# Language-conditioned residual block with decaying traces, gates and layer normalisation

A Trainium2 kernel in raw Bass, and a series of changes to it. Each change is traced through the code, then its result is given.

The kernel works through 16 tiles of 512 tokens. `run_slots` unrolls the first and last slots and loops over the rest in pairs, and each slot joins the end of the previous tile, the body of the current one and the start of the next. TensorE multiplies and transposes into PSUM banks taken in a fixed order, ScalarE applies activations and copies, VectorE does normalisation, scans and elementwise products, GpSimd adds and takes powers, and SyncE moves data by DMA. Many products run on operands split into a high and a low part, which keeps precision. All order between engines, and much of it within VectorE, comes from explicit semaphores, most of whose cumulative counts per tile are computed by `upto`.

## The inputs

The reference program's inputs, by name, type and shape:

~~~text
x: float32 [8, 1024, 512]
itok_B_0_8: int32 [8]
condB_tauraws: float32 [8]
cond_256: float32 [8, 128]
condB_bn2: float32 [8]
cond_1024: float32 [8, 512]
L0_cond_W1: float32 [10, 512, 128]
L0_cond_b1: float32 [10, 128]
L0_cond_W2: float32 [10, 128, 512]
L0_cond_b2: float32 [10, 512]
L0_cond_gamma: float32 [10, 512]
L0_cond_beta: float32 [10, 512]
L1_cond_tau_ctx: float32 []
L1_cond_Wg: float32 [512, 1024]
L1_cond_bg: float32 [512]
L1_cond_Wn1: float32 [128, 512]
L1_cond_bn1: float32 [128]
L1_cond_Wsoma: float32 [512, 512]
L1_cond_bsoma: float32 [512]
L1_cond_Wtemp: float32 [512, 512]
L1_cond_btemp: float32 [512]
L1_cond_Wout: float32 [512, 512]
L1_cond_gamma: float32 [512]
L1_cond_beta: float32 [512]
~~~

## The kernel

This version passes the check below. Parts that the changes do not touch are left out, as marked.

~~~python
import concourse.bass as bass
from concourse import mybir
from contextlib import ExitStack
P = 128
BATCHES, SEQ, C = 8, 1024, 512
A = 128
D = 8
LANGS = 10
TOK = 512
TILES = BATCHES * SEQ // TOK
NB = TOK // P
NC = C // P
L = 32
NI = P // L
NQ = 4
NH = D // NQ
SPANS = TOK // L
LEVELS = 10
EPS = 1e-5
HC = C // 2
PIECES = NB * NH * 2
AT_DBITS = 0
AT_DMASK = AT_DBITS + 5 * L
AT_QBITS = AT_DMASK + L
AT_QMASK = AT_QBITS + 5 * 32
AT_TBITS = AT_QMASK + 32
AT_RBITS = AT_TBITS + 5 * L
AT_IMASK = AT_RBITS + 5
BITS = AT_IMASK + NI
AL_JD, AL_Q, AL_ROW, AL_CTX = 0, 1, 3, 11
ALS = 12
def cond_resid_kernel(nc, x, xc, ids, w1, w2, b1, b2, g0, be0, wg, wn1, wsoma, wtemp, wout, wn2,
                      bg, g1, be1, cols, taus, bn2, blend, eye, bits, out):
    F = mybir.dt.float32
    R = mybir.dt.float32r
    ALU = mybir.AluOpType
    ACT = mybir.ActivationFunctionType
    AX = mybir.AxisListType
    out_tiles = out.rearrange("b (h t) c -> (b h) t c", t=TOK)
    ctx = ExitStack()
    with ctx:
        def sb(name, shape, dt=F):
            return ctx.enter_context(nc.sbuf_tensor(name, shape, dt))
        def bank(name):
            return ctx.enter_context(nc.psum_tensor(name, [P, 512], F))
        def sem(name):
            return ctx.enter_context(nc.semaphore(name))
# ... lines 48 to 83 left out
        U = sb("U", [P, 4, NI, HC])
# ... lines 85 to 88 left out
        V = [sb(f"V_{n}", [P, C]) for n in range(2)]
# ... lines 90 to 97 left out
        g_dram = nc.dram_tensor("g_spans", [2, P, C], F, kind="Internal").ap()
        x1_dram = nc.dram_tensor("x1_tiles", [2, P, NB * C], F, kind="Internal").ap()
# ... lines 100 to 123 left out
        stored = sem("stored")
        names = {"h": 1, "temp": 4, "n1": 1, "soma": 4, "trx": 4, "tt": 4, "out": 4, "y": 4, "wg": 4,
                 "m": 1, "mrep": 1, "S": 2, "Uused": PIECES // 2, "T": 4}
        full = {n: sem(f"{n}_full") for n in names}
        blend_spread = sem("blend_spread")
        split_hi = sem("split_hi")
        h_ready, gate_ready, h1_ready, soma_ready = sem("h_ready"), sem("gate_ready"), sem("h1_ready"), sem("soma_ready")
        msig_ready, sig_ready, x1hi_ready = sem("msig_ready"), sem("sig_ready"), sem("x1hi_ready")
        T_ready, thi_ready, out_copied, emahi_ready = sem("T_ready"), sem("thi_ready"), sem("out_copied"), sem("emahi_ready")
        setup_exp = sem("setup_exp")
        split_lo = [sem(f"split_lo{n}") for n in range(5)]
        setup_step = sem("setup_step")
        blend_ready = sem("blend_ready")
        tables_ready = sem("tables_ready")
        sg_ready, ln1_step, res_ready = sem("sg_ready"), sem("ln1_step"), sem("res_ready")
        y_ready, ln0_step, x1_ready = sem("y_ready"), sem("ln0_step"), sem("x1_ready")
        m_pre, m_ready, Bm_ready, mrep_ready, A_ready = sem("m_pre"), sem("m_ready"), sem("Bm_ready"), sem("mrep_ready"), sem("A_ready")
        pre_ready, g_ready, U_ready, V_ready = sem("pre_ready"), sem("g_ready"), sem("U_ready"), sem("V_ready")
        ema_ready, last_kept, emalo_ready = sem("ema_ready"), sem("last_kept"), sem("emalo_ready")
        x1lo_ready, tlo_ready = sem("x1lo_ready"), sem("tlo_ready")
        half_ready = sem("half_ready")
        rstd0_ready, rstd1_ready = sem("rstd0_ready"), sem("rstd1_ready")
        whole_ready, xb2_ready, xbeta_ready, x1b_ready = sem("whole_ready"), sem("xb2_ready"), sem("xbeta_ready"), sem("x1b_ready")
        def upto(per_tile, tile, j):
            return tile * per_tile + (j + 1)
        def run_slots(eng, slot, first=-1):
            pairs = (TILES - 2) // 2
            for k in range(first, 1):
                slot(k, k & 1, False, k >= 0, True, (k - 1) // 2)
            if first < 1:
                with eng.Fori(0, pairs) as r:
                    slot(r * 2 + 1, 1, True, True, True, r)
                    slot(r * 2 + 2, 0, True, True, True, r)
            for k in range(2 * pairs + 1, TILES + 1):
                slot(k, k & 1, True, k < TILES, k + 1 < TILES, (k - 1) // 2)
        chan_order = [("trx", 0, 0), ("trx", 0, 1), ("trx", 0, 2), ("temp", -1, 0), ("trx", 0, 3), ("temp", -1, 1), ("temp", -1, 2),
                      ("temp", -1, 3), ("h", 1, 0), ("n1", 0, 0), ("soma", 0, 0), ("soma", 0, 1), ("tt", 0, 0),
                      ("soma", 0, 2), ("tt", 0, 1), ("tt", 0, 2), ("soma", 0, 3), ("tt", 0, 3)]
        tok_order = [item for b in range(4) for item in (("out", -1, b), ("y", 1, b))] + [("wg", 0, b) for b in range(4)]
        tok_order_first = [("y", 1, b) for b in range(4)] + [("wg", 0, b) for b in range(4)]
        read_by = {"h": h_ready, "temp": sg_ready, "n1": h1_ready, "soma": soma_ready, "trx": x1lo_ready,
                   "tt": tlo_ready, "out": out_copied, "y": y_ready, "wg": pre_ready}
        def tok_order_of(k):
            return tok_order_first if isinstance(k, int) and k <= 0 else tok_order
        def bank_of(order, banks, name, j):
            at = [n for n, (s, _, i) in enumerate(order) if (s, i) == (name, j)][0]
            return banks[at % len(banks)]
# ... lines 171 to 188 left out
        def _(sp):
            def load_language(batch):
                one = sp.value_load(lang[0:1, bass.ds(batch, 1)], min_val=0, max_val=LANGS - 1)
                sp.dma_start(W1[:, :, :], w1[bass.ds(one, 1)].rearrange("a (n p) m -> p (a n) m", p=P)).then_inc(ld_lang, 16)
                sp.dma_start(W2[:, :], w2[bass.ds(one, 1)].rearrange("a p m -> p (a m)")).then_inc(ld_lang, 16)
                sp.dma_start(b1_col[:, :], b1[bass.ds(one, 1)].rearrange("a (p m) -> p (a m)", p=P)).then_inc(ld_lang, 16)
                for row, src in ((b2_row, b2), (gamma0_row, g0), (beta0_row, be0)):
                    sp.dma_start(row[:, :], src[bass.ds(one, 1)].to_broadcast([P, C])).then_inc(ld_lang, 16)
            def load_split(n, src, dst):
                sp.dma_start(dst, src.rearrange("(n p) m -> p n m", p=P)).then_inc(ld_split[n], 16)
            def load_x(tile):
                sp.dma_start(x_t[:, :, :], x[bass.ds(tile, 1)].rearrange("a (n p) c -> p (a n) c", p=P)).then_inc(ld_x, 16)
            def load_xT(tile):
                sp.dma_start(xT[:, :, :], xc[bass.ds(tile, 1)].rearrange("a (n p) t -> p (a n) t", p=P)).then_inc(ld_xT, 16)
# ... lines 203 to 220 left out
            def second_loads():
                sp.wait_ge(full["h"], 1)
                load_xT(1)
                sp.wait_ge(split_lo[1], 1)
                load_split(3, wg[C:2 * C], stage[0])
                sp.wait_ge(split_lo[2], 1)
                load_split(4, wtemp, stage[1])
                sp.wait_ge(x1_ready, NB)
                load_x(1)
                sp.dma_start(Wout[:, :, :], wout.rearrange("(n p) m -> p n m", p=P)).then_inc(ld_wout, 16)
                sp.dma_start(x1_dram[0], x1[0][:, :, :].rearrange("p b c -> p (b c)")).then_inc(x1_stored, 16)
            def slot(k, odd, has_prev, has_cur, has_next, r):
                if not has_prev:
                    second_loads()
                elif has_next:
                    if odd:
                        load_language(r + 1)
                    sp.wait_ge(U_ready, upto(PIECES, k - 1, 3 * PIECES // 4 - 1))
                    load_x(k + 1)
                    sp.wait_ge(U_ready, upto(PIECES, k - 1, PIECES - 1))
                    load_xT(k + 1)
                if has_prev:
                    if has_next:
                        sp.wait_ge(full["h"], upto(1, k + 1, 0))
                    else:
                        sp.wait_ge(U_ready, upto(PIECES, k - 1, PIECES - 1))
                    sp.dma_start(x1_back[:, :, :].rearrange("p b c -> p (b c)"), x1_dram[odd ^ 1]).then_inc(ld_back, 16)
                def store_result():
                    for b in range(NB):
                        sp.wait_ge(res_ready, upto(4, k - 1, b))
                        sp.dma_start(out_tiles[bass.ds(k - 1, 1), b * P:(b + 1) * P, :].rearrange("a p c -> p (a c)"),
                                     res[:, b, :]).then_inc(stored, 16)
                if not has_cur:
                    store_result()
                if has_cur:
                    for b in range(NB):
                        if b == 1 and has_prev:
                            store_result()
                        sp.wait_ge(g_ready, upto(4, k, b))
                        sp.dma_start(g_dram[b % 2], g[:, b % 2, :]).then_inc(g_stored, 16)
                        sp.wait_ge(g_stored, 16 * upto(4, k, b))
                        for q in range(NQ):
                            sp.dma_start(grep[b % 2][q * L:(q + 1) * L, :, :],
                                         g_dram[b % 2].rearrange("(i s) c -> s i c", s=L)).then_inc(grep_in[b % 2], 16)
                if has_next:
                    sp.wait_ge(x1_stored, 16 * upto(1, k, 0))
                    sp.dma_start(x1_dram[odd ^ 1], x1[odd ^ 1][:, :, :].rearrange("p b c -> p (b c)")).then_inc(x1_stored, 16)
            first_loads()
            run_slots(sp, slot, first=0)
# ... lines 270 to 272 left out
        def _(pool):
            nc.gpsimd.memset(minus_half, -0.5).then_inc(half_ready, 1)
            pool.wait_ge(half_ready, 1)
            def split(n, stage_n, hi, lo):
                pool.wait_ge(split_hi, n + 1)
                nc.gpsimd.tensor_tensor(lo, stage[stage_n], hi.bitcast(F), ALU.subtract).then_inc(split_lo[n], 1)
            def slot(k, odd, has_prev, has_cur, has_next, r):
                if has_cur:
                    for n in range(NC):
                        if n == 0:
                            if has_prev:
                                pool.wait_ge(full["Uused"], upto(PIECES // 2, k - 1, PIECES // 2 - 1))
                            pool.wait_ge(x1lo_ready, upto(4, k, NB - 1))
                        if n == 0 and not has_prev:
                            pool.wait_ge(blend_spread, 1)
                        nc.gpsimd.tensor_tensor(ema[:, n, :], x1T[0][:, n, :].bitcast(F), x1T[1][:, n, :].bitcast(F),
                                                ALU.add).then_inc(whole_ready, 1)
                if has_next:
                    pool.wait_ge(ld_x, 16 * upto(1, k + 1, 0))
                    if odd:
                        pool.wait_ge(ld_lang, 96 * (r + 2))
                    for b in range(NB):
                        if has_prev:
                            pool.wait_ge(g_ready, upto(4, k - 1, b))
                            if b == 0:
                                pool.wait_ge(x1_stored, 16 * upto(1, k - 1, 0))
                        nc.gpsimd.tensor_tensor(x1[odd ^ 1][:, b, :], x_t[:, b, :], b2_row[:, :], ALU.add).then_inc(xb2_ready, 1)
                    for b in range(NB):
                        pool.wait_ge(xb2_ready, upto(4, k + 1, b))
                        nc.gpsimd.tensor_tensor(x_t[:, b, :], x_t[:, b, :], beta0_row[:, :], ALU.add).then_inc(xbeta_ready, 1)
                if has_prev:
                    pool.wait_ge(ld_back, 16 * upto(1, k - 1, 0))
                    if isinstance(k, int):
                        pool.wait_ge(ld_rows, 16 * 4)
                    for b in range(NB):
                        nc.gpsimd.tensor_tensor(x1_back[:, b, :], x1_back[:, b, :], beta1_row[:, :], ALU.add).then_inc(x1b_ready, 1)
                    pool.wait_ge(ln1_step, upto(13, k - 1, 8))
                    nc.gpsimd.tensor_tensor(rstd1, rstd1, minus_half, ALU.pow).then_inc(rstd1_ready, 1)
                if has_next:
                    if not has_cur:
                        split(1, 0, Wsoma[0][:, :, :], Wsoma[1][:, :, :])
                    pool.wait_ge(ln0_step, upto(13, k + 1, 8))
                    nc.gpsimd.tensor_tensor(rstd0, rstd0, minus_half, ALU.pow).then_inc(rstd0_ready, 1)
            slot(-1, 1, False, False, True, -1)
            split(2, 1, Wg[0][:, 0:NC, :], Wg[1][:, 0:NC, :])
            run_slots(pool, slot, first=0)
        @block.scalar
        def _(act):
            def split(n, stage_n, dst):
                act.wait_ge(ld_split[n], 16)
                nc.scalar.activation(dst, stage[stage_n], ACT.Identity).then_inc(split_hi, 1)
            def slot(k, odd, has_prev, has_cur, has_next, r):
                def high(name, b, dst, ready):
                    act.wait_ge(full[name], upto(4, k, b))
                    nc.scalar.activation(dst[0][:, :, b * P:(b + 1) * P],
                                         bank_of(chan_order, chan, name, b)[:, :].rearrange("p (n t) -> p n t", n=NC),
                                         ACT.Identity).then_inc(ready, 1)
                def soma_gelu(e):
                    act.wait_ge(full["soma"], upto(4, k, e))
                    nc.scalar.activation(soma[:, e, :], bank_of(chan_order, chan, "soma", e)[:, :], ACT.Gelu,
                                         bias=col[:, 1 + e:2 + e]).then_inc(soma_ready, 1)
# ... lines 334 to 336 left out
                for e in range(NC):
                    if has_prev:
                        ps = bank_of(chan_order, chan, "temp", e)
                        act.wait_ge(full["temp"], upto(4, k - 1, e))
                        nc.scalar.activation(ps[:, :], ps[:, :], ACT.Sigmoid, bias=col[:, 5 + e:6 + e]).then_inc(gate_ready, 1)
                    if has_cur and e == 0:
                        high("trx", 3, x1T, x1hi_ready)
                if has_next:
                    act.wait_ge(full["h"], upto(1, k + 1, 0))
                    nc.scalar.activation(hid[:, :], bank_of(chan_order, chan, "h", 0)[:, :], ACT.Relu,
                                         bias=b1_col[:, :]).then_inc(h_ready, 1)
                if has_cur:
                    for n in range(NC):
                        act.wait_ge(ema_ready, upto(4, k, n))
                        nc.scalar.activation(seq[0][:, n, :], ema[:, n, :], ACT.Identity).then_inc(emahi_ready, 1)
                if has_prev:
                    for b in range(NB):
                        act.wait_ge(full["out"], upto(4, k - 1, b))
                        nc.scalar.activation(res[:, b, :], bank_of(tok_order_of(k), tokp, "out", b)[:, :],
                                             ACT.Identity).then_inc(out_copied, 1)
                if has_cur:
                    if not has_prev:
                        split(3, 0, Wg[0][:, NC:2 * NC, :])
                    act.wait_ge(full["n1"], upto(1, k, 0))
                    nc.scalar.activation(hid[:, :], bank_of(chan_order, chan, "n1", 0)[:, :], ACT.Gelu,
                                         bias=col[:, 0:1]).then_inc(h1_ready, 1)
                    if not has_prev:
                        act.wait_ge(split_lo[3], 1)
                    soma_gelu(0)
                    act.wait_ge(m_pre, upto(1, k, 0))
                    nc.scalar.activation(m_nat, m_nat, ACT.Sigmoid).then_inc(msig_ready, 1)
                def open_gate(b):
                    act.wait_ge(pre_ready, upto(4, k, b))
                    nc.scalar.activation(g[:, b % 2, :], g[:, b % 2, :], ACT.Sigmoid).then_inc(sig_ready, 1)
                def trace(b):
                    act.wait_ge(full["T"], upto(4, k, b))
                    nc.scalar.activation(T_sb[b % 2][:, :], Tp[b % 2][:, :], ACT.Identity).then_inc(T_ready, 1)
                if has_cur:
                    for b in range(3):
                        open_gate(b)
                        if b == 0 and not has_prev:
                            split(4, 1, Wtemp[0][:, :, :])
                    trace(0)
                    open_gate(3)
                    trace(1)
                    soma_gelu(1)
                    high("tt", 0, seq, thi_ready)
                    trace(2)
                    soma_gelu(2)
                    high("tt", 1, seq, thi_ready)
                    high("tt", 2, seq, thi_ready)
                    trace(3)
                    soma_gelu(3)
                    high("tt", 3, seq, thi_ready)
            act.wait_ge(ld_small, 96)
            nc.scalar.activation(alpha[:, 0, :], alpha[:, 0, :], ACT.Exp).then_inc(setup_exp, 1)
            act.wait_ge(blend_ready, 1)
            nc.scalar.activation(blend_c, blend_c, ACT.Exp).then_inc(setup_exp, 1)
            act.wait_ge(blend_spread, 1)
            for hh in range(NH):
                nc.scalar.activation(w_qs[:, hh, :], Tp[hh][:, :], ACT.Identity)
            nc.scalar.activation(w_jd[:, :], smp[:, :], ACT.Identity).then_inc(setup_exp, 1)
            slot(-1, 1, False, False, True, -1)
            split(0, 2, Wn1[0][:, :, :])
# ... lines 401 to 404 left out
        def _(dve):
            steps = [0]
            def link(ins):
                steps[0] += 1
                ins.then_inc(setup_step, 1)
                dve.wait_ge(setup_step, steps[0])
            V_ = nc.vector
            def split(n, stage_n, dst):
                dve.wait_ge(split_hi, n + 1)
                V_.tensor_tensor(dst[1], stage[stage_n], dst[0].bitcast(F), ALU.subtract).then_inc(split_lo[n], 1)
            def power(dst, at, level, column):
                for n in range(5):
                    bit = con[:, at + 32 * n:at + 32 * (n + 1)]
                    a = alpha_1[:, level + n, column:column + 1]
                    link(V_.tensor_scalar(dst if n == 0 else factor, bit, a, 1.0, ALU.mult, ALU.add))
                    if n:
                        link(V_.tensor_tensor(dst, dst, factor, ALU.mult))
# ... lines 422 to 441 left out
            def decay_tables():
# ... lines 443 to 460 left out
                V_.tensor_tensor(Rpow[:, :, :], power_s.unsqueeze(1).to_broadcast([P, NI, D]),
                                 con[:, AT_IMASK:AT_IMASK + NI].unsqueeze(2).to_broadcast([P, NI, D]),
                                 ALU.mult).then_inc(tables_ready, 1)
                dve.wait_ge(tables_ready, 1)
            def slot(k, odd, has_prev, has_cur, has_next, r):
                new = x1[odd ^ 1]
                def low(name, b, dst, hi_ready, ready):
                    dve.wait_ge(hi_ready, upto(4, k, b))
                    at = slice(b * P, (b + 1) * P)
                    V_.tensor_tensor(dst[1][:, :, at], bank_of(chan_order, chan, name, b)[:, :].rearrange("p (n t) -> p n t", n=NC),
                                     dst[0][:, :, at].bitcast(F), ALU.subtract).then_inc(ready, 1)
                def context(n):
                    if odd and n == 0:
                        dve.wait_ge(last_kept, upto(1, k - 1, 0))
                    dve.wait_ge(whole_ready, upto(4, k, n))
                    V_.tensor_tensor_scan(ema[:, n, :], alpha_ctx[:, 0:1].to_broadcast([P, TOK]), ema[:, n, :],
                                          ema_last[:, n:n + 1] if odd else 0.0, ALU.mult, ALU.add).then_inc(ema_ready, 1)
                if has_cur:
                    for b in range(3):
                        low("trx", b, x1T, x1hi_ready, x1lo_ready)
                for e in range(NC):
                    if has_prev:
                        dve.wait_ge(gate_ready, upto(4, k - 1, e))
                        V_.tensor_tensor(soma[:, e, :], bank_of(chan_order, chan, "temp", e)[:, :], soma[:, e, :],
                                         ALU.mult).then_inc(sg_ready, 1)
                    if has_cur:
                        if e == 0:
# ... lines 488 to 492 left out
                if has_cur:
                    context(NC - 1)
                    for n in range(NC):
                        dve.wait_ge(emahi_ready, upto(4, k, n))
                        V_.tensor_tensor(seq[1][:, n, :], ema[:, n, :], seq[0][:, n, :].bitcast(F), ALU.subtract).then_inc(emalo_ready, 1)
                    V_.tensor_copy(ema_last, ema[:, :, TOK - 1]).then_inc(last_kept, 1)
                def input_statistics(b):
                    dve.wait_ge(y_ready, upto(4, k + 1, b))
                    V_.bn_stats(stats0[odd][:, b, :], new[:, b, :]).then_inc(ln0_step, 1)
                for b in range(NB):
                    if has_prev:
                        dve.wait_ge(out_copied, upto(4, k - 1, b))
                        V_.bn_stats(stats1[odd][:, b, :], res[:, b, :]).then_inc(ln1_step, 1)
                    if has_next:
                        dve.wait_ge(full["y"], upto(4, k + 1, b))
                        dve.wait_ge(xb2_ready, upto(4, k + 1, b))
                        V_.tensor_tensor(new[:, b, :], bank_of(tok_order_of(k), tokp, "y", b)[:, :], new[:, b, :],
                                         ALU.add).then_inc(y_ready, 1)
                        if b:
                            if b == NB - 1 and has_prev:
                                dve.wait_ge(ln1_step, upto(13, k - 1, NB - 1))
                            input_statistics(b - 1)
                if has_next:
# ... lines 516 to 518 left out
                if has_prev:
                    for b in range(NB):
                        if isinstance(k, int):
                            dve.wait_ge(ln1_step, upto(13, k - 1, b))
                        V_.bn_aggr(mv1[:, b, :], stats1[odd][:, b, :]).then_inc(ln1_step, 1)
                    dve.wait_ge(ln1_step, upto(13, k - 1, 7))
                    V_.tensor_scalar(rstd1, mv1[:, :, 1], EPS, None, ALU.add).then_inc(ln1_step, 1)
                    for b in range(NB):
                        if b == NB - 1 and has_next:
                            dve.wait_ge(ln0_step, upto(13, k + 1, NB - 1))
                        V_.scalar_tensor_tensor(res[:, b, :], res[:, b, :], mv1[:, b, 0:1], gamma1_row[:, :],
                                                ALU.subtract, ALU.mult).then_inc(ln1_step, 1)
                if has_next:
                    for b in range(NB):
                        if isinstance(k, int):
                            dve.wait_ge(ln0_step, upto(13, k + 1, b))
                        V_.bn_aggr(mv0[:, b, :], stats0[odd][:, b, :]).then_inc(ln0_step, 1)
                    dve.wait_ge(ln0_step, upto(13, k + 1, 7))
                    V_.tensor_scalar(rstd0, mv0[:, :, 1], EPS, None, ALU.add).then_inc(ln0_step, 1)
                if has_cur:
                    dve.wait_ge(full["m"], upto(1, k, 0))
                    V_.tensor_tensor(m_nat, smp[:, 0:NB * D].rearrange("p (b d) -> p b d", b=NB),
                                     bn2_row[:, :].unsqueeze(1).to_broadcast([P, NB, D]), ALU.add).then_inc(m_pre, 1)
                def result():
                    dve.wait_ge(rstd1_ready, upto(1, k - 1, 0))
                    for b in range(NB):
                        dve.wait_ge(ln1_step, upto(13, k - 1, 9 + b))
                        dve.wait_ge(x1b_ready, upto(4, k - 1, b))
                        V_.scalar_tensor_tensor(res[:, b, :], res[:, b, :], rstd1[:, b:b + 1], x1_back[:, b, :],
                                                ALU.mult, ALU.add).then_inc(res_ready, 1)
                if has_prev and not has_cur:
                    result()
                if has_cur:
                    dve.wait_ge(msig_ready, upto(1, k, 0))
                    V_.tensor_scalar(m_nat, m_nat, 0.5, None, ALU.add).then_inc(m_ready, 1)
                if has_next:
                    for b in range(NB):
                        V_.scalar_tensor_tensor(new[:, b, :], new[:, b, :], mv0[:, b, 0:1], gamma0_row[:, :],
                                                ALU.subtract, ALU.mult).then_inc(ln0_step, 1)
                def input_normed():
                    dve.wait_ge(rstd0_ready, upto(1, k + 1, 0))
                    for b in range(NB):
                        dve.wait_ge(ln0_step, upto(13, k + 1, 9 + b))
                        dve.wait_ge(xbeta_ready, upto(4, k + 1, b))
                        V_.scalar_tensor_tensor(new[:, b, :], new[:, b, :], rstd0[:, b:b + 1], x_t[:, b, :],
                                                ALU.mult, ALU.add).then_inc(x1_ready, 1)
                if has_next:
                    input_normed()
                if has_cur:
                    dve.wait_ge(m_ready, upto(1, k, 0))
                    V_.tensor_tensor(Bm[:, :, :, :], m_nat.unsqueeze(2).to_broadcast([P, NB, NI, D]),
                                     Rpow[:, :, :].unsqueeze(1).to_broadcast([P, NB, NI, D]), ALU.mult).then_inc(Bm_ready, 1)
                    def products(b, hh):
                        for c in range(2):
                            n = 4 * b + 2 * hh + c
                            if hh == 0 and c == 0:
                                dve.wait_ge(grep_in[b % 2], 64 * upto(2, k, b // 2))
                            if c == 0 and b == 0:
                                if has_prev and hh == 1:
                                    dve.wait_ge(stored, 16 * upto(4, k - 1, NB - 1))
                            elif c == 0:
                                dve.wait_ge(full["Uused"], upto(PIECES // 2, k, n // 2 - 2))
                            at = slice(c * HC, (c + 1) * HC)
                            V_.tensor_tensor(U[:, (n + 2) % 4, :, :], grep[b % 2][:, :, at],
                                             w_qs[:, hh, at].unsqueeze(1).to_broadcast([P, NI, HC]), ALU.mult).then_inc(U_ready, 1)
                    def gate_logits(b):
                        dve.wait_ge(full["wg"], upto(4, k, b))
                        if b == 2:
                            dve.wait_ge(full["S"], upto(2, k, 0))
                        V_.tensor_tensor(g[:, b % 2, :], bank_of(tok_order_of(k), tokp, "wg", b)[:, :], bg_row[:, :],
                                         ALU.add).then_inc(pre_ready, 1)
                    def gated(b):
                        dve.wait_ge(sig_ready, upto(4, k, b))
                        V_.tensor_tensor(g[:, b % 2, :], g[:, b % 2, :], x1[odd][:, b, :], ALU.mult).then_inc(g_ready, 1)
                    def span_states(half):
                        rows = slice(half * 64, half * 64 + 64)
                        dve.wait_ge(full["S"], upto(2, k, half))
                        V_.tensor_tensor(V[odd][rows, :], smp[rows, :], w_jd[rows, :], ALU.mult).then_inc(V_ready, 1)
                    if not has_prev:
                        dve.wait_ge(ld_rows, 16 * 4)
                    gate_logits(0)
                    dve.wait_ge(full["mrep"], upto(1, k, 0))
                    V_.tensor_copy(m_rep.rearrange("p (b i) h -> p b i h", b=NB),
                                   smp[:, 32:32 + NI * NB * NH].rearrange("p (i b h) -> p b i h", i=NI, b=NB)).then_inc(mrep_ready, 1)
                    gated(0)
                    if has_prev:
                        result()
                    else:
                        split(4, 1, [w[:, :, :] for w in Wtemp])
                        dve.wait_ge(setup_exp, 3)
                    dve.wait_ge(mrep_ready, upto(1, k, 0))
                    V_.tensor_tensor(Arep[:, :, :, :],
                                     m_rep.unsqueeze(3).to_broadcast([P, NB * NI, NH, L]),
                                     Dpow[:, :, :].unsqueeze(1).to_broadcast([P, NB * NI, NH, L]),
                                     ALU.mult).then_inc(A_ready, 1)
                    gate_logits(1)
                    gated(1)
                    products(0, 0)
                    gate_logits(2)
                    products(0, 1)
                    gated(2)
                    span_states(0)
                    products(1, 0)
                    products(1, 1)
                    gate_logits(3)
                    gated(3)
                    products(2, 0)
                    span_states(1)
                    products(2, 1)
                    low("tt", 0, seq, thi_ready, tlo_ready)
                    products(3, 0)
                    products(3, 1)
                    low("tt", 1, seq, thi_ready, tlo_ready)
                    low("tt", 2, seq, thi_ready, tlo_ready)
                    low("tt", 3, seq, thi_ready, tlo_ready)
# ... lines 634 to 638 left out
        def _(pe):
            def product(dst, lhsT, rhs, steps, signal):
                for n in range(steps):
                    last = nc.tensor.matmul(dst, lhsT(n), rhs(n), start=(n == 0), stop=(n == steps - 1))
                last.then_inc(full[signal], 1)
            def split_product(dst, lhsT, rhs, steps, first=True, final=True):
                for n in range(steps):
                    for m, (a, b) in enumerate(((0, 0), (0, 1), (1, 0))):
                        last = nc.tensor.matmul(dst, lhsT(a, n), rhs(b, n), start=(first and n == 0 and m == 0),
                                                stop=(final and n == steps - 1 and m == 2))
                return last
            def slot(k, odd, has_prev, has_cur, has_next, r):
                def chan_bank(name, j):
                    wait_bank(pe, chan_order, chan, k, name, j)
                    return bank_of(chan_order, chan, name, j)
                def tok_bank(name, j):
                    wait_bank(pe, tok_order_of(k), tokp, k, name, j)
                    return bank_of(tok_order_of(k), tokp, name, j)
                def x1_by_channels(b):
                    ps = chan_bank("trx", b)
                    pe.wait_ge(x1_ready, upto(4, k, b))
                    for n in range(NC):
                        last = nc.tensor.transpose(ps[:, n * P:(n + 1) * P], x1[odd][:, b, n * P:(n + 1) * P], ident[:, :])
                    last.then_inc(full["trx"], 1)
                def temporal_gate(e):
                    ps = chan_bank("temp", e)
                    if e == 0:
                        pe.wait_ge(tlo_ready, upto(4, k - 1, NB - 1))
                        if isinstance(k, int):
                            pe.wait_ge(split_lo[4], 1)
                    at = slice(e * P, (e + 1) * P)
                    split_product(ps[:, :], lambda a, n: Wtemp[a][:, n, at], lambda a, n: seq[a][:, n, :],
                                  NC).then_inc(full["temp"], 1)
                def soma_of(e):
                    ps = chan_bank("soma", e)
                    at = slice(e * P, (e + 1) * P)
                    split_product(ps[:, :], lambda a, n: Wsoma[a][:, n, at], lambda a, n: x1T[a][:, n, :],
                                  NC).then_inc(full["soma"], 1)
                if has_cur:
                    for b in range(3):
# ... lines 679 to 690 left out
                for b in range(NB):
                    if has_prev:
                        if b == 0:
                            pe.wait_ge(sg_ready, upto(4, k - 1, NC - 1))
                            if isinstance(k, int):
                                pe.wait_ge(ld_wout, 16)
# ... lines 697 to 726 left out
                def value_gate(b, part):
                    ps = tok_bank("wg", b) if part == 0 else bank_of(tok_order_of(k), tokp, "wg", b)
                    src, at = (x1T, seq)[part], slice(b * P, (b + 1) * P)
                    last = split_product(ps[:, :], lambda a, n: src[a][:, n, at], lambda a, n: Wg[a][:, part * NC + n, :],
                                         NC, first=part == 0, final=part == 1)
                    if part:
                        last.then_inc(full["wg"], 1)
                def spread_modulation():
                    pe.wait_ge(m_ready, upto(1, k, 0))
                    for i in range(NI):
                        for q in range(NQ):
                            last = nc.tensor.matmul(smp[q * L:(q + 1) * L, 32 + 8 * i:40 + 8 * i], ident[:, i * L:(i + 1) * L],
                                                    U[:, 3, NI - 1, q:NB * D:NQ], start=True, stop=True)
                    last.then_inc(full["mrep"], 1)
                def span_states(half):
                    pe.wait_ge(g_ready, upto(4, k, 2 * half + 1))
                    if half == 0:
                        pe.wait_ge(Bm_ready, upto(1, k, 0))
                        pe.wait_ge(mrep_ready, upto(1, k, 0))
                    for b in (2 * half, 2 * half + 1):
                        last = nc.tensor.matmul(smp[b * 32:(b + 1) * 32, :], Bm[:, b, :, :].rearrange("p i d -> p (i d)"),
                                                g[:, b % 2, :], start=True, stop=True)
                    last.then_inc(full["S"], 1)
                def within_spans(b, hh):
                    if b == 0 and hh == 0:
                        pe.wait_ge(A_ready, upto(1, k, 0))
                    if hh == 0:
                        if b >= 2 or has_prev:
                            pe.wait_ge(T_ready, upto(4, k, b - 2))
                        elif b == 0:
                            pe.wait_ge(setup_exp, 3)
                    for c in range(2):
                        n = 4 * b + 2 * hh + c
                        pe.wait_ge(U_ready, upto(PIECES, k, n))
                        at = slice(c * HC, (c + 1) * HC)
                        for i in range(NI):
                            last = nc.tensor.matmul(Tp[b % 2][i * L:(i + 1) * L, at], Arep[:, b * NI + i, hh, :],
                                                    U[:, (n + 2) % 4, i, :], start=(hh == 0 and c == 0), stop=False)
                    last.then_inc(full["Uused"], 1)
                def from_before(b):
                    if b == 0 and not has_prev:
                        pe.wait_ge(tables_ready, 1)
                    pe.wait_ge(V_ready, upto(2, k, b // 2))
                    rows = slice(0, 64 * (b // 2 + 1))
                    if odd:
                        nc.tensor.matmul(Tp[b % 2][:, :], Epow[:, NB + b, :], V[0][:, :], start=False, stop=False)
                    nc.tensor.matmul(Tp[b % 2][:, :], Epow[rows, b, :], V[odd][rows, :],
                                     start=False, stop=True).then_inc(full["T"], 1)
                def trace_by_channels(b):
                    ps = chan_bank("tt", b)
                    pe.wait_ge(T_ready, upto(4, k, b))
                    for n in range(NC):
                        last = nc.tensor.transpose(ps[:, n * P:(n + 1) * P], T_sb[b % 2][:, n * P:(n + 1) * P], ident[:, :])
                    last.then_inc(full["tt"], 1)
                if has_cur:
                    value_gate(0, 0)
# ... lines 783 to 797 left out
                    span_states(1)
                    soma_of(1)
                    within_spans(2, 0)
                    trace_by_channels(0)
                    within_spans(2, 1)
                    from_before(2)
                    soma_of(2)
                    trace_by_channels(1)
                    within_spans(3, 0)
                    trace_by_channels(2)
                    within_spans(3, 1)
                    from_before(3)
                    soma_of(3)
                    trace_by_channels(3)
            pe.wait_ge(ld_small, 96)
            pe.wait_ge(blend_ready, 2)
            for n in range(NC):
                at = slice(n * P, (n + 1) * P)
                for hh in range(NH):
                    nc.tensor.transpose(Tp[hh][:, at], blend_x[:, hh, n, :], ident[:, :])
                last = nc.tensor.transpose(smp[:, at], blend_x[:, 2, n, :], ident[:, :])
            last.then_inc(blend_spread, 1)
            run_slots(pe, slot)
# ... lines 821 to 825 left out
    def bits(at, n):
        n = np.clip(n, 0, 31)
        for k in range(5):
            con[:, at + 32 * k:at + 32 * (k + 1)] = (n >> k) & 1
# ... lines 830 to 840 left out
def kernel(x, itok_B_0_8, condB_tauraws, cond_256, condB_bn2, cond_1024, L0_cond_W1, L0_cond_b1, L0_cond_W2,
# ... lines 842 to 870 left out
    args = {n: nc.dram_tensor(f"in_{n}", a.shape, mybir.dt.from_np(a.dtype), kind="ExternalInput").ap()
            for n, a in arrays.items()}
    out = nc.dram_tensor("out", (BATCHES, SEQ, C), mybir.dt.float32, kind="ExternalOutput").ap()
# ... lines 874 to 877 left out
~~~

## The check

Each version is built for the chip and then run in the instruction-level simulator with its race detector on. The run must end, and the outputs must be finite and agree with the reference within bounds. A version can fail by a data race (a PSUM bank conflict among them), a semaphore race, a deadlock, NaN or inf, wrong values, a read of memory that it has not written, or a refusal by the build. The simulator fills memory that was never written with NaN and refuses most reads of bytes that still belong to an earlier tile.

## Change 1, to the kernel above

~~~diff
--- before.py
+++ after.py
@@ -562,6 +562,9 @@
                         dve.wait_ge(xbeta_ready, upto(4, k + 1, b))
                         V_.scalar_tensor_tensor(new[:, b, :], new[:, b, :], rstd0[:, b:b + 1], x_t[:, b, :],
                                                 ALU.mult, ALU.add).then_inc(x1_ready, 1)
+                if has_cur:
+                    dve.wait_ge(msig_ready, upto(1, k, 0))
+                    V_.tensor_scalar(m_nat, m_nat, 0.5, None, ALU.add).then_inc(m_ready, 1)
                 if has_next:
                     input_normed()
                 if has_cur:
~~~

The change adds to the vector engine's slot, just before `input_normed()`, a second copy of the block that waits on `msig_ready`, adds 0.5 to `m_nat` and increments `m_ready`. Two things are to be checked: whether `m_nat` holds the sigmoid plus 0.5 when `Bm` and `spread_modulation` read it, and whether the count of `m_ready` per tile matches the waits on `upto(1, k, 0)`.

In slot 0 both copies are issued. The first waits for `msig_ready` at 1, rewrites `m_nat` as itself plus 0.5 and increments `m_ready`. Four `scalar_tensor_tensor` instructions on `new` follow without a wait. The second copy waits for the same count of `msig_ready`, already met, which reports only ScalarE's sigmoid. Nothing there waits for `m_ready`, so the second copy reads `m_nat`, the part of `U` that PE reads as `U[:, 3, NI - 1, q:NB * D:NQ]`, with no order after the first copy's write. The Trainium skill, in "VectorE: DVE Perf Modes", says that the flush between VectorE instructions does not make a same-engine read after a write safe, and that AWS's compiler too takes it to need a semaphore. In tile 15 `has_next` is false and the copies stand back to back.

`m_ready` gains 2 per tile against waits for k + 1. In slot 0 the first copy alone satisfies `spread_modulation`, and `m_nat` ends at the sigmoid plus 1.0. That second fault needs the second copy's write. Its unordered read comes before the write, so the race in `U` is met first.

Verdict: it fails with a data race.

Result: the version failed with a data race.

~~~text
RaceCondition: Single-core race (core 0)
READ(U) without proper synchronization with prior op WRITE(U) which is DVE instruction #132, but this READ is only synchronized with DVE instructions through #131.
Prior Instruction I-1262 : DVE TensorScalarPtr wait:S[msig_ready]>=1 out=[dt.float32@U_set+3840:[[4096, 128], [1, 32]]] in=[dt.float32@U_set+3840:[[4096, 128], [1, 32]], 0.5] op0=AluOpType.add reverse0=False op1=AluOpType.bypass reverse1=False apply_transpose=False is_tensor_scalar_addr=False is_scalar_tensor_tensor=False is_tensor_tensor_scan=False negate_second_output=False  update:S[m_ready]++1
[cut]
~~~

## Change 2, to the kernel above

~~~diff
--- before.py
+++ after.py
@@ -130,12 +130,13 @@
         h_ready, gate_ready, h1_ready, soma_ready = sem("h_ready"), sem("gate_ready"), sem("h1_ready"), sem("soma_ready")
         msig_ready, sig_ready, x1hi_ready = sem("msig_ready"), sem("sig_ready"), sem("x1hi_ready")
         T_ready, thi_ready, out_copied, emahi_ready = sem("T_ready"), sem("thi_ready"), sem("out_copied"), sem("emahi_ready")
+        scaled_ready = sem("scaled_ready")
         setup_exp = sem("setup_exp")
         split_lo = [sem(f"split_lo{n}") for n in range(5)]
         setup_step = sem("setup_step")
         blend_ready = sem("blend_ready")
         tables_ready = sem("tables_ready")
-        sg_ready, ln1_step, res_ready = sem("sg_ready"), sem("ln1_step"), sem("res_ready")
+        sg_ready, ln1_step = sem("sg_ready"), sem("ln1_step")
         y_ready, ln0_step, x1_ready = sem("y_ready"), sem("ln0_step"), sem("x1_ready")
         m_pre, m_ready, Bm_ready, mrep_ready, A_ready = sem("m_pre"), sem("m_ready"), sem("Bm_ready"), sem("mrep_ready"), sem("A_ready")
         pre_ready, g_ready, U_ready, V_ready = sem("pre_ready"), sem("g_ready"), sem("U_ready"), sem("V_ready")
@@ -143,6 +144,7 @@
         x1lo_ready, tlo_ready = sem("x1lo_ready"), sem("tlo_ready")
         half_ready = sem("half_ready")
         rstd0_ready, rstd1_ready = sem("rstd0_ready"), sem("rstd1_ready")
+        res_ready = sem("res_ready")
         whole_ready, xb2_ready, xbeta_ready, x1b_ready = sem("whole_ready"), sem("xb2_ready"), sem("xbeta_ready"), sem("x1b_ready")
         def upto(per_tile, tile, j):
             return tile * per_tile + (j + 1)
@@ -313,6 +315,11 @@
                         split(1, 0, Wsoma[0][:, :, :], Wsoma[1][:, :, :])
                     pool.wait_ge(ln0_step, upto(13, k + 1, 8))
                     nc.gpsimd.tensor_tensor(rstd0, rstd0, minus_half, ALU.pow).then_inc(rstd0_ready, 1)
+                if has_prev:
+                    for b in range(NB):
+                        pool.wait_ge(scaled_ready, upto(4, k - 1, b))
+                        pool.wait_ge(x1b_ready, upto(4, k - 1, b))
+                        nc.gpsimd.tensor_tensor(res[:, b, :], res[:, b, :], x1_back[:, b, :], ALU.add).then_inc(res_ready, 1)
             slot(-1, 1, False, False, True, -1)
             split(2, 1, Wg[0][:, 0:NC, :], Wg[1][:, 0:NC, :])
             run_slots(pool, slot, first=0)
@@ -365,6 +372,11 @@
                     soma_gelu(0)
                     act.wait_ge(m_pre, upto(1, k, 0))
                     nc.scalar.activation(m_nat, m_nat, ACT.Sigmoid).then_inc(msig_ready, 1)
+                if has_prev:
+                    act.wait_ge(rstd1_ready, upto(1, k - 1, 0))
+                    for b in range(NB):
+                        act.wait_ge(ln1_step, upto(13, k - 1, 9 + b))
+                        nc.scalar.activation(res[:, b, :], res[:, b, :], ACT.Identity, scale=rstd1[:, b:b + 1]).then_inc(scaled_ready, 1)
                 def open_gate(b):
                     act.wait_ge(pre_ready, upto(4, k, b))
                     nc.scalar.activation(g[:, b % 2, :], g[:, b % 2, :], ACT.Sigmoid).then_inc(sig_ready, 1)
@@ -539,18 +551,6 @@
                     dve.wait_ge(full["m"], upto(1, k, 0))
                     V_.tensor_tensor(m_nat, smp[:, 0:NB * D].rearrange("p (b d) -> p b d", b=NB),
                                      bn2_row[:, :].unsqueeze(1).to_broadcast([P, NB, D]), ALU.add).then_inc(m_pre, 1)
-                def result():
-                    dve.wait_ge(rstd1_ready, upto(1, k - 1, 0))
-                    for b in range(NB):
-                        dve.wait_ge(ln1_step, upto(13, k - 1, 9 + b))
-                        dve.wait_ge(x1b_ready, upto(4, k - 1, b))
-                        V_.scalar_tensor_tensor(res[:, b, :], res[:, b, :], rstd1[:, b:b + 1], x1_back[:, b, :],
-                                                ALU.mult, ALU.add).then_inc(res_ready, 1)
-                if has_prev and not has_cur:
-                    result()
-                if has_cur:
-                    dve.wait_ge(msig_ready, upto(1, k, 0))
-                    V_.tensor_scalar(m_nat, m_nat, 0.5, None, ALU.add).then_inc(m_ready, 1)
                 if has_next:
                     for b in range(NB):
                         V_.scalar_tensor_tensor(new[:, b, :], new[:, b, :], mv0[:, b, 0:1], gamma0_row[:, :],
@@ -562,6 +562,9 @@
                         dve.wait_ge(xbeta_ready, upto(4, k + 1, b))
                         V_.scalar_tensor_tensor(new[:, b, :], new[:, b, :], rstd0[:, b:b + 1], x_t[:, b, :],
                                                 ALU.mult, ALU.add).then_inc(x1_ready, 1)
+                if has_cur:
+                    dve.wait_ge(msig_ready, upto(1, k, 0))
+                    V_.tensor_scalar(m_nat, m_nat, 0.5, None, ALU.add).then_inc(m_ready, 1)
                 if has_next:
                     input_normed()
                 if has_cur:
@@ -601,9 +604,7 @@
                     V_.tensor_copy(m_rep.rearrange("p (b i) h -> p b i h", b=NB),
                                    smp[:, 32:32 + NI * NB * NH].rearrange("p (i b h) -> p b i h", i=NI, b=NB)).then_inc(mrep_ready, 1)
                     gated(0)
-                    if has_prev:
-                        result()
-                    else:
+                    if not has_prev:
                         split(4, 1, [w[:, :, :] for w in Wtemp])
                         dve.wait_ge(setup_exp, 3)
                     dve.wait_ge(mrep_ready, upto(1, k, 0))
~~~

The change replaces the vector engine's `result()` by a ScalarE scaling of `res` and a GpSimd addition of `x1_back`, and moves the 0.5 addition to `m_nat` later. Two things are to be checked: whether the waits among the engines, `scaled_ready` and `stored` included, form no cycle, and whether `res`, `rstd1` and `x1_back` are overwritten only after their new readers finish.

ScalarE's scaling waits on `rstd1_ready`, which GpSimd raises after count 9 of `ln1_step`, and on counts 10 to 13. VectorE issues all of these before `m_pre`. GpSimd's powers of `rstd1` and `rstd0` both stand ahead of its wait on `scaled_ready`, so `input_normed` is not held by it. The moved 0.5 addition waits on a sigmoid that ScalarE issues before the scaling. From there the chain runs one way: `scaled_ready`, GpSimd's sum, `res_ready`, SyncE's store, `stored`, `products(0, 1)`. SyncE reaches that store after `g_ready` of block 0, which `gated(0)` raises ahead of `products(0, 1)`. `scaled_ready` and `res_ready` each gain 4 per tile against `upto(4, k - 1, b)`, and `m_ready` still gains 1.

VectorE passes its wait on `stored` before `gate_logits(3)`, and ScalarE's `open_gate(3)` waits for that `pre_ready`, so the next `out` copy into `res` follows the stores. VectorE rewrites `rstd1` in the next slot, behind the same `stored` wait and so behind the scaling. SyncE reloads `x1_back` only after `store_result` has seen all four `res_ready` counts, raised by the sums that read it.

Verdict: it passes the check.

Result: the version passed the check.

## Change 3, on top of change 2

~~~diff
--- before.py
+++ after.py
@@ -136,7 +136,7 @@
         setup_step = sem("setup_step")
         blend_ready = sem("blend_ready")
         tables_ready = sem("tables_ready")
-        sg_ready, ln1_step = sem("sg_ready"), sem("ln1_step")
+        sg_ready, ln1_step, res_ready = sem("sg_ready"), sem("ln1_step"), sem("res_ready")
         y_ready, ln0_step, x1_ready = sem("y_ready"), sem("ln0_step"), sem("x1_ready")
         m_pre, m_ready, Bm_ready, mrep_ready, A_ready = sem("m_pre"), sem("m_ready"), sem("Bm_ready"), sem("mrep_ready"), sem("A_ready")
         pre_ready, g_ready, U_ready, V_ready = sem("pre_ready"), sem("g_ready"), sem("U_ready"), sem("V_ready")
@@ -144,7 +144,6 @@
         x1lo_ready, tlo_ready = sem("x1lo_ready"), sem("tlo_ready")
         half_ready = sem("half_ready")
         rstd0_ready, rstd1_ready = sem("rstd0_ready"), sem("rstd1_ready")
-        res_ready = sem("res_ready")
         whole_ready, xb2_ready, xbeta_ready, x1b_ready = sem("whole_ready"), sem("xb2_ready"), sem("xbeta_ready"), sem("x1b_ready")
         def upto(per_tile, tile, j):
             return tile * per_tile + (j + 1)
@@ -160,7 +159,7 @@
                 slot(k, k & 1, True, k < TILES, k + 1 < TILES, (k - 1) // 2)
         chan_order = [("trx", 0, 0), ("trx", 0, 1), ("trx", 0, 2), ("temp", -1, 0), ("trx", 0, 3), ("temp", -1, 1), ("temp", -1, 2),
                       ("temp", -1, 3), ("h", 1, 0), ("n1", 0, 0), ("soma", 0, 0), ("soma", 0, 1), ("tt", 0, 0),
-                      ("soma", 0, 2), ("tt", 0, 1), ("tt", 0, 2), ("soma", 0, 3), ("tt", 0, 3)]
+                      ("soma", 0, 2), ("tt", 0, 1), ("tt", 0, 2), ("tt", 0, 3), ("soma", 0, 3)]
         tok_order = [item for b in range(4) for item in (("out", -1, b), ("y", 1, b))] + [("wg", 0, b) for b in range(4)]
         tok_order_first = [("y", 1, b) for b in range(4)] + [("wg", 0, b) for b in range(4)]
         read_by = {"h": h_ready, "temp": sg_ready, "n1": h1_ready, "soma": soma_ready, "trx": x1lo_ready,
@@ -320,6 +319,10 @@
                         pool.wait_ge(scaled_ready, upto(4, k - 1, b))
                         pool.wait_ge(x1b_ready, upto(4, k - 1, b))
                         nc.gpsimd.tensor_tensor(res[:, b, :], res[:, b, :], x1_back[:, b, :], ALU.add).then_inc(res_ready, 1)
+                if has_cur:
+                    for b in range(NB):
+                        pool.wait_ge(sig_ready, upto(4, k, b))
+                        nc.gpsimd.tensor_tensor(g[:, b % 2, :], g[:, b % 2, :], x1[odd][:, b, :], ALU.mult).then_inc(g_ready, 1)
             slot(-1, 1, False, False, True, -1)
             split(2, 1, Wg[0][:, 0:NC, :], Wg[1][:, 0:NC, :])
             run_slots(pool, slot, first=0)
@@ -396,10 +399,10 @@
                     trace(2)
                     soma_gelu(2)
                     high("tt", 1, seq, thi_ready)
+                    trace(3)
                     high("tt", 2, seq, thi_ready)
-                    trace(3)
+                    high("tt", 3, seq, thi_ready)
                     soma_gelu(3)
-                    high("tt", 3, seq, thi_ready)
             act.wait_ge(ld_small, 96)
             nc.scalar.activation(alpha[:, 0, :], alpha[:, 0, :], ACT.Exp).then_inc(setup_exp, 1)
             act.wait_ge(blend_ready, 1)
@@ -574,6 +577,8 @@
                     def products(b, hh):
                         for c in range(2):
                             n = 4 * b + 2 * hh + c
+                            if b == 0 and hh == 0 and c == 0:
+                                dve.wait_ge(A_ready, upto(1, k, 0))
                             if hh == 0 and c == 0:
                                 dve.wait_ge(grep_in[b % 2], 64 * upto(2, k, b // 2))
                             if c == 0 and b == 0:
@@ -590,9 +595,6 @@
                             dve.wait_ge(full["S"], upto(2, k, 0))
                         V_.tensor_tensor(g[:, b % 2, :], bank_of(tok_order_of(k), tokp, "wg", b)[:, :], bg_row[:, :],
                                          ALU.add).then_inc(pre_ready, 1)
-                    def gated(b):
-                        dve.wait_ge(sig_ready, upto(4, k, b))
-                        V_.tensor_tensor(g[:, b % 2, :], g[:, b % 2, :], x1[odd][:, b, :], ALU.mult).then_inc(g_ready, 1)
                     def span_states(half):
                         rows = slice(half * 64, half * 64 + 64)
                         dve.wait_ge(full["S"], upto(2, k, half))
@@ -603,7 +605,6 @@
                     dve.wait_ge(full["mrep"], upto(1, k, 0))
                     V_.tensor_copy(m_rep.rearrange("p (b i) h -> p b i h", b=NB),
                                    smp[:, 32:32 + NI * NB * NH].rearrange("p (i b h) -> p b i h", i=NI, b=NB)).then_inc(mrep_ready, 1)
-                    gated(0)
                     if not has_prev:
                         split(4, 1, [w[:, :, :] for w in Wtemp])
                         dve.wait_ge(setup_exp, 3)
@@ -613,16 +614,13 @@
                                      Dpow[:, :, :].unsqueeze(1).to_broadcast([P, NB * NI, NH, L]),
                                      ALU.mult).then_inc(A_ready, 1)
                     gate_logits(1)
-                    gated(1)
                     products(0, 0)
+                    products(0, 1)
                     gate_logits(2)
-                    products(0, 1)
-                    gated(2)
                     span_states(0)
                     products(1, 0)
                     products(1, 1)
                     gate_logits(3)
-                    gated(3)
                     products(2, 0)
                     span_states(1)
                     products(2, 1)
@@ -805,11 +803,11 @@
                     soma_of(2)
                     trace_by_channels(1)
                     within_spans(3, 0)
-                    trace_by_channels(2)
                     within_spans(3, 1)
                     from_before(3)
+                    trace_by_channels(2)
+                    trace_by_channels(3)
                     soma_of(3)
-                    trace_by_channels(3)
             pe.wait_ge(ld_small, 96)
             pe.wait_ge(blend_ready, 2)
             for n in range(NC):
~~~

The change moves the gating of `g` by `x1` from the vector engine to GpSimd, reorders the closing `tt` and `soma` work, and adds a wait on `A_ready`. Two things are to be checked: whether `chan_order`, PE and ScalarE agree on an order that cannot deadlock, and whether each half of `g` is rewritten only after every read of its previous contents.

PE now issues `tt` 0, `soma` 2, `tt` 1, `tt` 2, `tt` 3, `soma` 3, and `chan_order` ends in that sequence. ScalarE reads them in it too, and VectorE's `low("tt", ...)` goes from 0 to 3. A bank's previous holder is therefore an earlier entry, whose readers need nothing later from PE. `trace(3)` now precedes `high("tt", 2, ...)`, but it waits on `from_before(3)`, which PE issues ahead of `trace_by_channels(2)` and which needs `products(3, 1)`, issued by VectorE ahead of `low("tt", 1, ...)`. The `high("tt", 1, ...)` before `trace(3)` has seen the last read of `T_sb[1]`. GpSimd's gating stands behind its sum, whose `scaled_ready` ScalarE raises ahead of `open_gate(0)`. No circle closes.

GpSimd raises `g_ready` four times per tile, each after `sig_ready`. `gate_logits(2)` waits for `full["S"]` of `span_states(0)`, which read both halves of `g`. SyncE's store of block 0 ends before `grep_in[0]` fills, and `products(0, 0)` awaits that ahead of `gate_logits(2)`. Block 1 has `products(1, 0)` ahead of `gate_logits(3)`. `span_states(1)`, `products(2, 0)` and `products(3, 0)` cover blocks 2 and 3 before the next tile. SyncE refills `grep[0]` after `g_ready` of block 2, which follows `gate_logits(2)` and so the reads of `products(0, 1)`, now ahead of it.

`A_ready` is raised earlier on the same queue, so its wait ends, and `Arep` has read `m_rep` before `U` is written.

Verdict: it passes the check.

Result: the version passed the check.
